# A change to a kernel

A Trainium2 kernel in Tile for eight cores. Each change is traced through the code before it is run; then its result is given, and at the end why.

## The inputs

From the reference program:

~~~python
kernel_name = 'mk_conv_preact_d1_conv_nhwc256_90a124'
_drawn_inputs = setup_float32
def setup_float32(seed: int = 0):
    np.random.seed(seed)
    _w = jnp.asarray
    def _rec_inputs():
        import jax
        import jax.numpy as jnp
        _gk = jax.random.key(0)
        x = -0.0003929 + 0.9999 * jax.random.normal(jax.random.fold_in(_gk, 1), (16, 64, 64, 256), jnp.float32)
        return x
    x = _rec_inputs()
    def _L0_conv_setup():
        import jax, jax.numpy as jnp
        import numpy as np
        B, H, W, C = (16, 64, 64, 256)
        key = jax.random.key(0)
        k1, k2, k3 = jax.random.split(key, 3)
        x = jax.random.normal(k1, (B, H, W, C), dtype=jnp.float32)
        W_qkv = jax.random.normal(k2, (C, 3 * C), dtype=jnp.float32) / np.sqrt(C)
        W_out = jax.random.normal(k3, (C, C), dtype=jnp.float32) / np.sqrt(C)
        b_out = jnp.zeros((C,), dtype=jnp.float32)
        return {'x': x, 'W_qkv': W_qkv, 'W_out': W_out, 'b_out': b_out}
    _L0_conv_all = _L0_conv_setup()
    _L0_conv_in = {k: v for k, v in _L0_conv_all.items() if k in ('W_qkv', 'W_out', 'b_out', )}
    del _L0_conv_all
    return {
        "x": x,
        "L0_conv_W_qkv": _L0_conv_in["W_qkv"],
        "L0_conv_W_out": _L0_conv_in["W_out"],
        "L0_conv_b_out": _L0_conv_in["b_out"],
    }
def setup_float32(seed=0):
    import zlib
    import numpy as np
    out = dict(_drawn_inputs(seed))
    spreads = {'L0_conv_b_out': (0.0, 0.1)}
    factors = {}
    for name, (base, spread) in spreads.items():
        noise = np.random.default_rng([zlib.crc32(name.encode()), seed]).standard_normal(out[name].shape)
        drawn = base * np.exp(spread * noise) if base else spread * noise
        out[name] = jnp.asarray(drawn.astype(out[name].dtype))
    for name, factor in factors.items():
        out[name] = (out[name] * factor).astype(out[name].dtype)
    return out
def setup_inputs():
    return {k: jnp.asarray(v).astype(jnp.bfloat16) for k, v in setup_float32(0).items()}
~~~

## The kernel

This version passes the check below.

~~~python
import re
import ml_dtypes
import numpy as np
from concourse import bass, mybir
from concourse.libnrt import PhysicalAddress, logical_to_physical_core_id
from concourse.replica_groups import get_dma_mask_from_physical
GROUPS = [list(range(8))]
WAVES = [4] * 8
LAND = 6
HALVES = 2
PIECES = tuple((i, i + 1) for i in range(7))
DEPTH = 4
BF = mybir.dt.bfloat16
F32 = mybir.dt.float32
ALU = mybir.AluOpType
ACTF = mybir.ActivationFunctionType
WARM = 15
LO, HI = 1e-20, 1e20
def _order():
    o = []
    text = """d0 warm tr00 tr01 x3 wa x3 sa0 s0 g0 tr10 x2 tr11 x3 d1 h100 bprep0 wb x2 w0 h101 b11 k00 sa1 k01 tr20 s1 g1 t00
        t01 send0 y0 d2 bprep1 w1 tr21 k10 bpreq0 b20 k11 b21 c00 c10 c20 ca0 t10 sa2 s2 g2 c30 t11 fh000 cb0 fh010 fh001
        send1 o000 bprep2 fh011 o001 f01 w2 z000 tr30 o010 k20 o011 z001 bpreq1 tr31 c01 c11 k21 h300 h301 c21 bpreq2 t20 h310 c31
        t21 send2 z010 z011 h311 sa3 ca1 cb1 f10 s3 g3 o10 f11 o11 tr40 bprep3 w3 c02 c12 z10 h400 tr41 h401"""
    last = len(WAVES) - 1
    for i in range(2, last + 1):
        p, n, q, u = i - 1, i + 1, i + 2, i + 3
        text += f" k{n}0" * (n <= last) + f" c0{i}" * (i > 2) + f" h{q}10 h{q}11 sa{q}" * (q <= last) + f" k{n}1" * (n <= last)
        text += f" c1{i}" * (i > 2) + " q" * (i == last) + f" s{q} g{q}" * (q <= last) + f" tr{u}0" * (u <= last)
        text += f" c2{i}" + f" bpreq{n} t{n}0" * (n <= last) + f" c3{i}" + f" t{n}1 send{n}" * (n <= last)
        text += f" h{u}00 h{u}01" * (u <= last) + f" z{p}1 ca{i} cb{i}" + f" bprep{q} w{q}" * (q <= last)
        text += f" f{i}0 o{i}0 f{i}1" + f" tr{u}1" * (u <= last) + f" o{i}1"
        text += f" z{i}0"
    text += f" v z{last}1 end"
    for s in text.split():
        m = re.fullmatch(r"(warm|end|wa|wb|sa|ca|cb|fh|send|bprep|bpreq|tr|c|[ktfodbxwhsgzyqvp])(\d*)", s)
        name, digits = m.groups()
        if name == "c":
            name, digits = "c" + digits[0], digits[1:]
        o.append((name, int(digits)) if name == "x" else (name, *(int(d) for d in digits)))
    return o
ORDER = _order()
def input_shard_spec():
    return {}
def _phys(arm, rank):
    chip0 = arm.logical - arm.logical % 8
    return logical_to_physical_core_id(chip0 + rank, arm.node_id_4, trn_type="TRN2")
def _fallback(tc, xrows, orows, *, ident, gmat, wqkv, wqT, wvo, wqs, bout, ones, ident2):
    nc = tc.nc
    X = mybir.AxisListType.X
    with (
        tc.sbuf_pool(name="fx", bufs=1) as fx,
        tc.sbuf_pool(name="fs", bufs=2) as fs,
        tc.psum_pool(name="fp", bufs=2) as fp,
        tc.psum_pool(name="fT", bufs=1) as fT,
        tc.For_i(0, 16, 1) as b,
    ):
        xt = fx.tile([128, 32, 258], BF, name="fxt")
        xT = fx.tile([128, 2, 4096], BF, name="fxT")
        kT = fx.tile([128, 2, 4096], F32, name="fkT")
        eT = fx.tile([128, 2, 4096], BF, name="feT")
        ex = fx.tile([128, 32, 256], BF, name="fex")
        res = fx.tile([128, 32, 256], BF, name="fres")
        nc.vector.memset(xt[:, :, 255:257], 1.0)
        nc.sync.dma_start(
            out=xt[:, :, 0:256], in_=xrows[bass.ds(b * 4096, 4096), :].rearrange("(p t) c -> p t c", t=32)
        )
        for j in range(32):
            ps = fp.tile([128, 2, 128], BF, name="fa")
            for cc in range(2):
                nc.tensor.transpose(ps[:, cc, :], xt[:, j, cc * 128 : (cc + 1) * 128], ident[:])
            nc.scalar.copy(xT[:, :, j * 128 : (j + 1) * 128], ps[:])
        bs = fs.tile([128, 2, 8, 6], F32, name="fbs")
        st = fs.tile([128, 2, 3], F32, name="fst")
        gst = fs.tile([128, 2, 3], F32, name="fgst")
        a = fs.tile([128, 2], F32, name="fa2")
        for cc in range(2):
            for h in range(8):
                nc.vector.bn_stats(bs[:, cc, h, :], xT[:, cc, h * 512 : (h + 1) * 512])
            nc.vector.bn_aggr(st[:, cc, 0:2], bs[:, cc, :, :].rearrange("p k s -> p (k s)"))
        nc.vector.tensor_tensor(st[:, :, 2], st[:, :, 0], st[:, :, 0], ALU.mult)
        ps = fp.tile([128, 2, 3], F32, name="fb")
        nc.tensor.matmul(
            ps[:].rearrange("p c s -> p (c s)"), lhsT=gmat[:], rhs=st[:].rearrange("p c s -> p (c s)"),
            start=True, stop=True,
        )
        nc.vector.tensor_copy(gst[:], ps[:])
        nc.vector.tensor_tensor(a[:], gst[:, :, 0], gst[:, :, 0], ALU.mult)
        nc.vector.tensor_tensor(a[:], gst[:, :, 2], a[:], ALU.subtract)
        nc.vector.tensor_tensor(a[:], gst[:, :, 1], a[:], ALU.add)
        nc.vector.tensor_scalar(a[:], a[:], 0.0, 1e-5, ALU.max, ALU.add)
        nc.scalar.activation(a[:], a[:], ACTF.Ln)
        nc.scalar.activation(a[:], a[:], ACTF.Exp, scale=-0.5)
        wk = fs.tile([128, 2, 256], BF, name="fwk")
        nm = fs.tile([128, 2], F32, name="fnm")
        mb = fs.tile([128, 2, 2], BF, name="fmb")
        bw = fs.tile([128, 2, 256], F32, name="fbw")
        nc.vector.tensor_scalar(nm[:], gst[:, :, 0], -1.0, None, ALU.mult)
        nc.vector.tensor_copy(mb[:, :, 0], gst[:, :, 0])
        nc.vector.tensor_scalar(mb[:, :, 1], mb[:, :, 0], -1.0, None, ALU.mult)
        for cc in range(2):
            nc.vector.tensor_scalar(wk[:, cc, :], wqkv[:, cc, 256:512], a[:, cc : cc + 1], None, ALU.mult)
            nc.vector.tensor_scalar(bw[:, cc, :], wqs[:], nm[:, cc : cc + 1], a[:, cc : cc + 1], ALU.mult, ALU.mult)
        mx = fs.tile([128, 2, 9], F32, name="fmx")
        for dc in range(2):
            for h in range(8):
                ps = fp.tile([128, 512], F32, name="fb")
                for cc in range(2):
                    nc.tensor.matmul(
                        ps[:], lhsT=wk[:, cc, dc * 128 : (dc + 1) * 128], rhs=xT[:, cc, h * 512 : (h + 1) * 512],
                        start=cc == 0, stop=cc == 1,
                    )
                nc.vector.tensor_copy(kT[:, dc, h * 512 : (h + 1) * 512], ps[:])
                nc.vector.reduce_max(mx[:, dc, h : h + 1], kT[:, dc, h * 512 : (h + 1) * 512], X)
            nc.vector.reduce_max(mx[:, dc, 8:9], mx[:, dc, 0:8], X)
            nc.vector.tensor_scalar(mx[:, dc, 8:9], mx[:, dc, 8:9], -1.0, None, ALU.mult)
            for h in range(8):
                nc.scalar.activation(
                    eT[:, dc, h * 512 : (h + 1) * 512], kT[:, dc, h * 512 : (h + 1) * 512], ACTF.Exp,
                    bias=mx[:, dc, 8:9],
                )
        for j in range(32):
            ps = fp.tile([128, 2, 128], BF, name="fa")
            for dc in range(2):
                nc.tensor.transpose(ps[:, dc, :], eT[:, dc, j * 128 : (j + 1) * 128], ident[:])
            nc.scalar.copy(ex[:, j, :].rearrange("p (d f) -> p d f", d=2), ps[:])
        rc = fs.tile([128, 2], F32, name="frc")
        tn = fs.tile([128, 2, 256], BF, name="ftn")
        for dc in range(2):
            T = fT.tile([128, 257], F32, name=f"fT{dc}")
            for j in range(32):
                nc.tensor.matmul(
                    T[:], lhsT=ex[:, j, dc * 128 : (dc + 1) * 128], rhs=xt[:, j, 0:257], start=j == 0, stop=j == 31
                )
            nc.vector.reciprocal(rc[:, dc : dc + 1], T[:, 256:257])
            nc.vector.tensor_scalar(tn[:, dc, :], T[:, 0:256], rc[:, dc : dc + 1], None, ALU.mult)
        rt = fs.tile([128, 2, 256], BF, name="frt")
        m2 = fs.tile([128, 2, 256], BF, name="fm2")
        bias = fs.tile([128, 256], F32, name="fbias")
        ps = fp.tile([128, 2, 256], F32, name="fb")
        for cc in range(2):
            for dc in range(2):
                nc.tensor.matmul(
                    ps[:, cc, :], lhsT=tn[:, dc, cc * 128 : (cc + 1) * 128], rhs=wqT[:, dc, :],
                    start=dc == 0, stop=dc == 1,
                )
        for cc in range(2):
            nc.vector.scalar_tensor_tensor(rt[:, cc, :], ps[:, cc, :], a[:, cc : cc + 1], bw[:, cc, :], ALU.mult, ALU.add)
        ps = fp.tile([128, 2, 256], F32, name="fb")
        for qc in range(2):
            for cc in range(2):
                nc.tensor.matmul(
                    ps[:, qc, :], lhsT=rt[:, cc, qc * 128 : (qc + 1) * 128], rhs=wvo[:, cc, :],
                    start=cc == 0, stop=cc == 1,
                )
        for qc in range(2):
            nc.vector.scalar_tensor_tensor(
                m2[:, qc, :], ps[:, qc, :], a[:, qc : qc + 1], ident2[:, qc, :], ALU.mult, ALU.add
            )
        ps = fp.tile([128, 256], F32, name="fb")
        nc.tensor.matmul(ps[:], lhsT=ones[0:1, 0:128], rhs=bout[:], start=True, stop=False)
        for i, rhs in ((0, ident2), (1, m2)):
            for qc in range(2):
                nc.tensor.matmul(
                    ps[:], lhsT=mb[:, qc, i : i + 1].to_broadcast([128, 128]), rhs=rhs[:, qc, :],
                    start=False, stop=i == 1 and qc == 1,
                )
        nc.scalar.copy(bias[:], ps[:])
        for j in range(32):
            ps = fp.tile([128, 256], F32, name="fb")
            for cc in range(2):
                nc.tensor.matmul(
                    ps[:], lhsT=xT[:, cc, j * 128 : (j + 1) * 128], rhs=m2[:, cc, :], start=cc == 0, stop=cc == 1
                )
            nc.vector.tensor_tensor(res[:, j, :], ps[:], bias[:], ALU.add)
        nc.sync.dma_start(
            out=orows[bass.ds(b * 4096, 4096), :].rearrange("(p t) c -> p t c", t=32), in_=res[:]
        )
def kernel(tc, ins, outs):
    nc = tc.nc
    x = ins["x"]
    out = outs[0]
    xrows = x.rearrange("b h w c -> (b h w) c")
    orows = out.rearrange("b h w c -> (b h w) c")
    pid = nc.sync.partition_id()
    gs = sorted({g for g in WAVES})
    ident_np = np.eye(128, dtype=np.float32).astype(ml_dtypes.bfloat16)
    g_np = np.kron(np.eye(16), np.ones((8, 8)) / 8.0).astype(np.float32)
    sel_np = np.zeros((8, 48, 4 * len(gs)), np.float32)
    for gi, g in enumerate(gs):
        for p in range(8):
            for r in range(8):
                if r // g == p // g:
                    for s in range(6):
                        sel_np[p, r * 6 + s, gi * 4 + s // 3 * 2 + min(s % 3, 1)] = 1.0 / g
    ident_d = nc.inline_tensor(ident_np, name="ident_c")
    g_d = nc.inline_tensor(g_np, name="gmat_c")
    sel_d = nc.inline_tensor(sel_np.reshape(8 * 48, 4 * len(gs)), name="sel_c")
    waves = []
    b0 = 0
    for g in WAVES:
        waves.append((g, b0, 4096 // g, 8 // g))
        b0 += 8 // g
    assert b0 == 16
    wave_first = []
    n = 0
    for g, b, n_w, nch in waves:
        wave_first.append(n)
        n += nch
    nw = len(waves)
    E = mybir.EngineType
    with tc.sbuf_pool(name="const", bufs=1) as cp:
        ident = cp.tile([128, 128], BF, name="ident")
        gmat = cp.tile([128, 128], F32, name="gmat")
        wqkv = cp.tile([128, 2, 768], BF, name="wqkv")
        wout = cp.tile([128, 2, 256], BF, name="wout")
        sel = cp.tile([48, 4 * len(gs)], F32, name="sel")
        bout = cp.tile([1, 256], BF, name="bout")
        ones = cp.tile([128, 512], BF, name="ones")
        ident2 = cp.tile([128, 2, 256], BF, name="ident2")
        wqT = cp.tile([128, 2, 256], BF, name="wqT")
        wvT = cp.tile([128, 2, 256], BF, name="wvT")
        wvo = cp.tile([128, 2, 256], BF, name="wvo")
        wqs = cp.tile([128, 256], F32, name="wqs")
        flag = cp.tile([1, 1], mybir.dt.int32, name="flag")
        with (
            tc.sbuf_pool(name="big", bufs=1) as bp,
            tc.sbuf_pool(name="xp", bufs=16) as xp,
            tc.sbuf_pool(name="xq", bufs=7) as xq,
            tc.sbuf_pool(name="wp", bufs=2) as wp,
            tc.sbuf_pool(name="ep", bufs=2) as ep,
            tc.sbuf_pool(name="op", bufs=4) as op,
            tc.psum_pool(name="pt", bufs=2) as pt,
            tc.psum_pool(name="pm", bufs=2) as pm,
            tc.psum_pool(name="pT", bufs=1) as pT,
        ):
            stl = [bp.tile([48, 128], F32, name=f"stl{w}") for w in range(nw)]
            tls = [
                bp.tile([128, g - 1, 2, 257], BF, name=f"tl{w}") if g > 1 else None
                for w, (g, b, n_w, nch) in enumerate(waves)
            ]
            lands = [bp.tile([128, 7, 1024], BF, name=f"land{i}") for i in range(LAND)]
            rland = bp.tile([128, 16], F32, name="rland")
            rall = bp.tile([128, 16], F32, name="rall")
            nc.gpsimd.memset(rland[:], 1.0)
            shared = [t[:] for t in (rland, *stl, *(t for t in tls if t is not None), *lands)]
            scratch = nc.dram_tensor("gate_scratch", [nw, 2], BF)
            xn, xT = [], []
            def load_chunk(w, k):
                g, b, n_w, nch = waves[w]
                t = xp.tile([128, 4, 258], BF, name="xn")
                nc.gpsimd.memset(t[:, :, 255:257], 1.0)
                src = xrows[bass.ds(pid * n_w + (b * 4096 + k * 512), 512), :]
                nc.sync.dma_start(out=t[:, :, 0:256], in_=src.rearrange("(p t) c -> p t c", t=4))
                xn.append(t)
            def load(i):
                if i == 0:
                    nc.scalar.dma_start(out=ident[:], in_=ident_d[:, :])
                    nc.scalar.dma_start(out=gmat[:], in_=g_d[:, :])
                    load_chunk(0, 0)
                    load_chunk(0, 1)
                    nc.sync.dma_start(out=wqkv[:], in_=ins["L0_conv_W_qkv"].rearrange("(c p) d -> p c d", p=128))
                    nc.sync.dma_start(out=sel[:], in_=sel_d[bass.ds(pid * 48, 48), :])
                    nc.sync.dma_start(out=wout[:], in_=ins["L0_conv_W_out"].rearrange("(c p) d -> p c d", p=128))
                    load_chunk(1, 0)
                    load_chunk(1, 1)
                    load_chunk(2, 0)
                    load_chunk(2, 1)
                    nc.sync.dma_start(out=bout[:], in_=ins["L0_conv_b_out"].rearrange("(o c) -> o c", o=1))
                    nc.gpsimd.memset(ident2[:], 0.0)
                    for c in range(2):
                        nc.gpsimd.tensor_copy(ident2[:, c, c * 128 : (c + 1) * 128], ident[:])
                else:
                    rest = [(w, k) for w in (range(3, 4) if i == 1 else range(4, nw)) for k in range(waves[w][3])]
                    for w, k in rest:
                        load_chunk(w, k)
            curT = []
            st_w = {}
            def new_T(first=False):
                T = [pT.tile([128, 512], F32, name=f"T{i}") for i in range(2)]
                if not first:
                    curT[:] = T
                    return T
                nc.tensor.matmul(
                    T[0][:, 257:512], lhsT=ones[:, 0:128], rhs=ones[:, 0:255], start=True, stop=True, skip_group_check=True
                )
                curT[:] = T
                return T
            def fill(n):
                for i in range(n):
                    nc.tensor.matmul(
                        curT[0][:, 257:512], lhsT=ones[:, 0:128], rhs=ones[:, 0:255], start=False, stop=True,
                        skip_group_check=True,
                    )
            def warm():
                nc.vector.memset(ones[:], 1.0)
                st_w[0] = {"T": new_T(True)}
                fill(WARM)
            def weights():
                for off, dst in ((0, wqT), (512, wvT)):
                    ps = pt.tile([128, 2, 256], BF, name="ptx")
                    for dc in range(2):
                        for cc in range(2):
                            nc.tensor.transpose(
                                ps[:, dc, cc * 128 : (cc + 1) * 128],
                                wqkv[:, cc, off + dc * 128 : off + (dc + 1) * 128],
                                ident[:],
                            )
                    nc.scalar.copy(dst[:], ps[:])
            def weights_b():
                ps = pt.tile([128, 2, 256], F32, name="ptx")
                for cc in range(2):
                    for ec in range(2):
                        nc.tensor.matmul(
                            ps[:, cc, :], lhsT=wvT[:, ec, cc * 128 : (cc + 1) * 128], rhs=wout[:, ec, :],
                            start=ec == 0, stop=ec == 1,
                        )
                nc.scalar.copy(wvo[:], ps[:])
                ps = pt.tile([128, 2, 256], F32, name="ptx")
                for dc in range(2):
                    nc.tensor.matmul(ps[:, 0, :], lhsT=ones[:, 0:128], rhs=wqT[:, dc, :], start=dc == 0, stop=dc == 1)
                nc.scalar.copy(wqs[:], ps[:, 0, :])
            bss = {}
            def tr(w, k):
                g, b, n_w, nch = waves[w]
                if k == 0:
                    bss[w] = wp.tile([128, 2, nch, 6], F32, name="bs")
                t = xn[wave_first[w] + k]
                tt = xq.tile([128, 2, 512], BF, name="xT")
                xT.append(tt)
                if w == 0:
                    for cc in range(2):
                        ps = pm.tile([128, 512], BF, name="mm") if k else pt.tile([128, 512], BF, name="ptx")
                        for j in range(4):
                            nc.tensor.transpose(
                                ps[:, j * 128 : (j + 1) * 128], t[:, j, cc * 128 : (cc + 1) * 128], ident[:]
                            )
                        nc.vector.bn_stats(bss[w][:, cc, k, :], ps[:])
                        nc.scalar.copy(tt[:, cc, :], ps[:])
                    return
                ps = pt.tile([128, 2, 512], BF, name="ptx")
                for j in range(4):
                    for cc in range(2):
                        nc.tensor.transpose(
                            ps[:, cc, j * 128 : (j + 1) * 128], t[:, j, cc * 128 : (cc + 1) * 128], ident[:]
                        )
                nc.scalar.copy(tt[:], ps[:])
            def bn_half(w, k, cc):
                nc.vector.bn_stats(bss[w][:, cc, k, :], xT[wave_first[w] + k][:, cc, :])
            def bn(w, k):
                tt = xT[wave_first[w] + k]
                for cc in range(2):
                    nc.vector.bn_stats(bss[w][:, cc, k, :], tt[:, cc, :])
            st_ps, st_x = {}, {}
            def stat_aggr(w):
                st = wp.tile([128, 2, 3], F32, name="st")
                for cc in range(2):
                    nc.vector.bn_aggr(st[:, cc, 0:2], bss[w][:, cc, :, :].rearrange("p k s -> p (k s)"))
                nc.vector.tensor_tensor(st[:, :, 2], st[:, :, 0], st[:, :, 0], ALU.mult)
                st_ps[w] = st
            def stat(w):
                st = st_ps[w]
                ps = curT[1][0:6, 260:388] if w not in (0, 2) else pm.tile([6, 128], F32, name="mm")
                nc.tensor.matmul(
                    ps[:], lhsT=st[:].rearrange("p c s -> p (c s)"), rhs=gmat[:], start=True, stop=True, skip_group_check=True
                )
                st_ps[w] = ps
            def stat_send(w):
                ps = st_ps[w]
                stx = wp.tile([6, 128], F32, name="stx")
                st_x[w] = stx
                nc.vector.tensor_copy(stx[:], ps[:])
                inc = cc_.remote_dma_broadcast_einops(
                    stl[w][:], stx[:], remote_sem=sem_st[w], repeat="R p f -> S (R p) f"
                )
                cc_.wait_inc(sem_st[w], inc, acquire=[stl[w][:]])
            def bprep(w):
                gi = gs.index(waves[w][0])
                ps = curT[1][:, 400:404].rearrange("p (c s) -> p c s", c=2) if w else pm.tile([128, 2, 2], F32, name="mm")
                nc.tensor.matmul(
                    ps[:].rearrange("p c s -> p (c s)"), lhsT=stl[w][:], rhs=sel[:, gi * 4 : gi * 4 + 4],
                    start=True, stop=True, skip_group_check=True,
                )
                gst = wp.tile([128, 2, 2], F32, name="gst")
                a = wp.tile([128, 2], F32, name="a")
                nc.vector.tensor_copy(gst[:], ps[:])
                nc.vector.tensor_tensor(a[:], gst[:, :, 0], gst[:, :, 0], ALU.mult)
                nc.vector.tensor_tensor(a[:], ps[:, :, 1], a[:], ALU.subtract)
                nc.vector.tensor_scalar(a[:], a[:], 0.0, 1e-5, ALU.max, ALU.add)
                nc.scalar.activation(a[:], a[:], ACTF.Ln)
                nc.scalar.activation(a[:], a[:], ACTF.Exp, scale=-0.5)
                st_w.setdefault(w, {}).update(gst=gst, a=a)
            def wscale(w):
                a = st_w[w]["a"]
                wk = wp.tile([128, 2, 256], BF, name="wk")
                for cc in range(2):
                    if w > 1:
                        nc.scalar.activation(wk[:, cc, :], wqkv[:, cc, 256:512], ACTF.Copy, scale=a[:, cc : cc + 1])
                    else:
                        nc.vector.tensor_scalar(wk[:, cc, :], wqkv[:, cc, 256:512], a[:, cc : cc + 1], None, ALU.mult)
                st_w[w]["wk"] = wk
            def bprep2(w):
                d = st_w[w]
                mb = wp.tile([128, 2, 2], BF, name="mb")
                bw = wp.tile([128, 2, 256], F32, name="bw")
                nm = wp.tile([128, 2], F32, name="nm")
                for cc in range(2):
                    nc.scalar.activation(nm[:, cc : cc + 1], d["gst"][:, cc, 0:1], ACTF.Copy, scale=d["a"][:, cc : cc + 1])
                nc.scalar.copy(mb[:, 0, :], d["gst"][:, :, 0])
                nc.scalar.activation(mb[:, 1, :], mb[:, 0, :], ACTF.Copy, scale=-1.0)
                for cc in range(2):
                    nc.scalar.activation(bw[:, cc, :], wqs[:], ACTF.Copy, scale=nm[:, cc : cc + 1])
                d.update(mb=mb, bw=bw)
            es = {}
            def kmm(w, k):
                tt, wk = xT[wave_first[w] + k], st_w[w]["wk"]
                kp = pm.tile([128, 4, 256], F32, name="mm")
                for j in range(4):
                    for cc in range(2):
                        nc.tensor.matmul(
                            kp[:, j, :], lhsT=tt[:, cc, j * 128 : (j + 1) * 128], rhs=wk[:, cc, :],
                            start=cc == 0, stop=cc == 1,
                        )
                e = ep.tile([128, 4, 256], BF, name="e")
                nc.scalar.activation(e[:], kp[:], ACTF.Exp)
                es[w, k] = e
            def tmm(w, k):
                nch = waves[w][3]
                if k == 0:
                    if w:
                        st_w[w]["T"] = new_T()
                T, e, t = st_w[w]["T"], es[w, k], xn[wave_first[w] + k]
                for j in range(4):
                    for dc in range(2):
                        nc.tensor.matmul(
                            T[dc][:, 0:257], lhsT=e[:, j, dc * 128 : (dc + 1) * 128], rhs=t[:, j, 0:257],
                            start=k == 0 and j == 0, stop=k == nch - 1 and j == 3,
                            skip_group_check=True,
                        )
            def done_T(w):
                cc_.wait_inc(
                    sem_lt[w], 16, acquire_for_writing=[st_w[w]["tx"][:]], block_collective=True
                )
            def tsend(w):
                g = waves[w][0]
                T, tl = st_w[w]["T"], tls[w]
                if g == 1:
                    return
                tx = wp.tile([128, 2, 257], BF, name="tx")
                nc.vector.tensor_copy(tx[:, 0, :], T[0][:, 0:257])
                nc.scalar.copy(tx[:, 1, :], T[1][:, 0:257])
                for arm in tc.SwitchCoreId([E.Pool], n=256):
                    r = arm.logical % 8
                    base = r - r % g
                    dsts, mask = [], 0xFFFF
                    for d in range(1, g):
                        ph = _phys(arm, base + ((r - base) ^ d))
                        pa = PhysicalAddress.from_phys(ph, node_id=arm.node_id_4)
                        mask &= get_dma_mask_from_physical(arm.pa.phys, ph)
                        dsts.append(bass.Dst(tl[:, d - 1, :, :], rid=pa.rid, pnc=pa.pnc, write_sem=sem_t[w].sem))
                    assert mask == 0xFFFF
                    cc_.remote_dma_fused(
                        [bass.RemoteDMATransfer(dma_engine_mask=mask, src=tx[:], dsts=dsts)], local_sem=sem_lt[w]
                    )
                    if w:
                        done_T(w - 1)
                cc_.wait_inc(sem_t[w], 16 * (g - 1), acquire=[tl[:]])
                st_w[w]["tx"] = tx
            def c0(w):
                d, tl = st_w[w], tls[w]
                dsum = wp.tile([128, 2, 1], F32, name="dsum")
                nc.vector.reduce_sum(
                    dsum[:, :, 0], tl[:, :, :, 256:257].rearrange("p i d o -> p d (i o)"), mybir.AxisListType.X
                )
                nc.vector.tensor_tensor(dsum[:], dsum[:], d["tx"][:, :, 256:257], ALU.add)
                nc.vector.reciprocal(rall[:, 2 * w : 2 * w + 2], dsum[:, :, 0])
            def c1(w):
                g = waves[w][0]
                d = st_w[w]
                tl = tls[w]
                rc = rall[:, 2 * w : 2 * w + 2]
                tn = wp.tile([128, 2, 256], BF, name="tn")
                d["tn"] = tn
                T = pt.tile([128, 2, 256], F32, name="ptx")
                for dc in range(2):
                    for i in range(g):
                        nc.tensor.matmul(
                            T[:, dc, :], lhsT=ident[:], rhs=d["tx"][:, dc, 0:256] if i == 0 else tl[:, i - 1, dc, 0:256],
                            start=i == 0, stop=i == g - 1,
                        )
                for dc in range(2):
                    nc.vector.tensor_scalar(tn[:, dc, :], T[:, dc, :], rc[:, dc : dc + 1], None, ALU.mult)
            def c2(w):
                d = st_w[w]
                ps = pt.tile([128, 2, 256], F32, name="ptx")
                rt = wp.tile([128, 2, 256], BF, name="rt")
                for cc in range(2):
                    for dc in range(2):
                        nc.tensor.matmul(
                            ps[:, cc, :], lhsT=d["tn"][:, dc, cc * 128 : (cc + 1) * 128], rhs=wqT[:, dc, :],
                            start=dc == 0, stop=dc == 1,
                        )
                for cc in range(2):
                    nc.vector.scalar_tensor_tensor(
                        rt[:, cc, :], ps[:, cc, :], d["a"][:, cc : cc + 1], d["bw"][:, cc, :], ALU.mult, ALU.subtract
                    )
                d["rt"] = rt
            def c3(w):
                d = st_w[w]
                ps = pt.tile([128, 2, 256], F32, name="ptx")
                for qc in range(2):
                    for cc in range(2):
                        nc.tensor.matmul(
                            ps[:, qc, :], lhsT=d["rt"][:, cc, qc * 128 : (qc + 1) * 128], rhs=wvo[:, cc, :],
                            start=cc == 0, stop=cc == 1,
                        )
                m2 = wp.tile([128, 2, 256], BF, name="m2")
                for qc in range(2):
                    nc.vector.scalar_tensor_tensor(
                        m2[:, qc, :], ps[:, qc, :], d["a"][:, qc : qc + 1], ident2[:, qc, :], ALU.mult, ALU.add
                    )
                d["m2"] = m2
            def c4a(w):
                d = st_w[w]
                mb = d["mb"]
                ps = pt.tile([128, 256], F32, name="ptx")
                nc.tensor.matmul(ps[:], lhsT=ones[0:1, 0:128], rhs=bout[:], start=True, stop=False)
                for qc in range(2):
                    nc.tensor.matmul(ps[:], lhsT=mb[:, 0, qc : qc + 1].to_broadcast([128, 128]), rhs=ident2[:, qc, :], start=False, stop=False)
                d["bp"] = ps
            def c4b(w):
                d = st_w[w]
                mb, m2, ps = d["mb"], d["m2"], d["bp"]
                for qc in range(2):
                    nc.tensor.matmul(ps[:], lhsT=mb[:, 1, qc : qc + 1].to_broadcast([128, 128]), rhs=m2[:, qc, :], start=False, stop=qc == 1)
                bias = wp.tile([128, 1, 256], F32, name="bias")
                nc.scalar.copy(bias[:, 0, :], ps[:])
                d["bias"] = bias
            def rsend():
                for arm in tc.SwitchCoreId([E.Pool], n=256):
                    r = arm.logical % 8
                    if r == 0:
                        cc_.wait_entry_barrier(synchronizes=[rland[:]])
                        cc_.wait_inc(sem_r, 8, acquire=[rland[:]])
                    elif r == 4:
                        root = _phys(arm, 0)
                        mask = get_dma_mask_from_physical(arm.pa.phys, root)
                        if mask == 0xFFFF:
                            mask = 0xAAAA
                        pa = PhysicalAddress.from_phys(root, node_id=arm.node_id_4)
                        cc_.remote_dma(
                            rland[:], rall[:], remote_sem=sem_r, pid=pa.pnc, routing_id=pa.rid, dma_engine_mask=mask,
                            local_sem=sem_lr,
                        )
            def verify():
                ok = bp.tile([128, 2, 16], F32, name="ok")
                oks = bp.tile([128, 1], F32, name="oks")
                onef = bp.tile([128, 1], F32, name="onef")
                nc.vector.memset(onef[:], 1.0)
                for i, t in enumerate((rall, rland)):
                    nc.vector.tensor_scalar(ok[:, i, :], t[:], HI, None, ALU.is_le)
                    nc.vector.scalar_tensor_tensor(ok[:, i, :], t[:], LO, ok[:, i, :], ALU.is_ge, ALU.mult)
                nc.vector.reduce_sum(oks[:], ok[:].rearrange("p i w -> p (i w)"), mybir.AxisListType.X)
                ps = pt.tile([1, 1], F32, name="ptx")
                nc.tensor.matmul(ps[:], lhsT=oks[:], rhs=onef[:], start=True, stop=True)
                nc.vector.tensor_scalar(flag[:], ps[:], 4095.5, None, ALU.is_lt)
                st_w["flag"] = nc.values_load(flag[0:1, 0:1], min_val=0, max_val=1)
            fps = {}
            mines = []
            def parts(i):
                return 2 if i < HALVES else 1
            def done_o(i):
                cc_.wait_inc(sem_lo[i], 8 * parts(i), acquire_for_writing=[mines[i][:]], block_collective=True)
            def end():
                for arm in tc.SwitchCoreId([E.Pool], n=256):
                    done_T(nw - 1)
                    if arm.logical % 8 == 4:
                        cc_.wait_inc(sem_lr, 8, acquire_for_writing=[rall[:]], block_collective=True)
                    if arm.logical % 8:
                        done_o(14)
                        done_o(15)
            def fin(w, k):
                g, b, n_w, nch = waves[w]
                d = st_w[w]
                tt = xT[wave_first[w] + k]
                fp = pm.tile([128, 4, 256], F32, name="mm")
                for j in range(4):
                    for cc in range(2):
                        nc.tensor.matmul(
                            fp[:, j, :], lhsT=tt[:, cc, j * 128 : (j + 1) * 128], rhs=d["m2"][:, cc, :],
                            start=cc == 0, stop=cc == 1,
                        )
                fps[w, k] = fp
            def fin_half(w, cc, h):
                tt = xT[wave_first[w]]
                if cc == 0:
                    fps[w, 0, h] = pm.tile([128, 2, 256], F32, name="mm")
                for j in (2 * h, 2 * h + 1):
                    nc.tensor.matmul(
                        fps[w, 0, h][:, j % 2, :], lhsT=tt[:, cc, j * 128 : (j + 1) * 128], rhs=st_w[w]["m2"][:, cc, :],
                        start=cc == 0 and j % 2 == 0, stop=cc == 1, skip_group_check=True,
                    )
            def out_chunk(w, k, h=0):
                i = wave_first[w] + k
                nh = parts(i)
                if h == 0:
                    mines.append(op.tile([128, 1024], BF, name="mine"))
                mine, land = mines[i], lands[i % LAND]
                fp = fps[w, k, h][:] if (w, k, h) in fps else fps[w, k][:, h * 4 // nh : (h + 1) * 4 // nh, :]
                n = 1024 // nh
                cols = slice(h * n, (h + 1) * n)
                nc.vector.tensor_tensor(
                    mine[:, cols].rearrange("p (t c) -> p t c", c=256), fp,
                    st_w[w]["bias"][:].to_broadcast([128, 4 // nh, 256]), ALU.add,
                )
                s = sem_o[i] if h == 0 else sem_p[i]
                if i >= LAND:
                    up = cc_.remote_sem_update_broadcast(sem_f[i - LAND], release=[land[:]])
                    cc_.wait_inc(
                        sem_f[i - LAND], up.ins.remote_sem_inc(), acquire_for_writing=[land[:]], block_collective=True
                    )
                for arm in tc.SwitchCoreId([E.Pool], n=256):
                    r = arm.logical % 8
                    if r == 0:
                        cc_.wait_entry_barrier(synchronizes=[land[:, :, cols]])
                        cc_.wait_inc(s, 7 * 8, acquire=[land[:, :, cols]])
                        continue
                    root = _phys(arm, 0)
                    mask = get_dma_mask_from_physical(arm.pa.phys, root)
                    if mask == 0xFFFF:
                        mask = 0x5555 if r % 2 else 0xAAAA
                    pa = PhysicalAddress.from_phys(root, node_id=arm.node_id_4)
                    cc_.remote_dma(
                        land[:, r - 1, cols], mine[:, cols], remote_sem=s, pid=pa.pnc, routing_id=pa.rid,
                        dma_engine_mask=mask, local_sem=sem_lo[i],
                    )
                    if i >= 2:
                        done_o(i - 2)
                if h == nh - 1:
                    with tc.If(pid == 0):
                        paced(
                            nc.sync.dma_start(
                                out=region(w, k)[:, 0:1, :], in_=mine[:].rearrange("p (o f) -> p o f", o=1)
                            )
                        )
            def region(w, k):
                g, b, n_w, nch = waves[w]
                return orows[b * 4096 : b * 4096 + 8 * n_w, :].rearrange(
                    "(r k p t) c -> k p r (t c)", r=8, k=nch, p=128, t=4
                )[k]
            def gate(w):
                nc.sync.dma_start(out=scratch[w : w + 1, :], in_=st_w[w]["tx"][0:1, 0, 0:2])
            stores = []
            def paced(store):
                if len(stores) >= DEPTH:
                    tc.add_manual_dep(
                        store.ins, stores[-DEPTH],
                        mybir.DependencyInfo(mybir.DependencyClass.Sync, mybir.DependencyReason.DATA),
                        reason="bounded store queue",
                    )
                stores.append(store.ins.name)
            def store_land(w, k, h=0):
                i = wave_first[w] + k
                n = 1024 // parts(i)
                cols = slice(h * n, (h + 1) * n)
                with tc.If(pid == 0):
                    for p0, p1 in PIECES[:: parts(i)]:
                        p1 = min(p0 + parts(i), 7)
                        paced(
                            nc.sync.dma_start(
                                out=region(w, k)[:, p0 + 1 : p1 + 1, cols], in_=lands[i % LAND][:, p0:p1, cols]
                            )
                        )
            nc.scalar.preload_act_table_set("natural_log_exp_and_others")
            n_f = 16 - LAND
            with (
                tc.collective(replica_groups=GROUPS, shared_outs=shared, sems=3 * nw + 34 + n_f + 7) as cc_,
                tc.manual_schedule(engines={E.PE, E.DVE, E.Activation, E.Pool, E.SP}),
            ):
                sem_st = cc_.sems[0:nw]
                sem_t = cc_.sems[nw : 2 * nw]
                sem_o = cc_.sems[2 * nw : 2 * nw + 16]
                sem_f = cc_.sems[2 * nw + 16 : 2 * nw + 16 + n_f]
                sem_lo = cc_.sems[2 * nw + 16 + n_f : 2 * nw + 32 + n_f]
                sem_lt = cc_.sems[2 * nw + 32 + n_f : 3 * nw + 32 + n_f]
                sem_r, sem_lr, *sem_p = cc_.sems[3 * nw + 32 + n_f :]
                for name, *args in ORDER:
                    {"d": load, "warm": warm, "tr": tr, "b": bn, "x": fill, "w": wscale, "sa": stat_aggr, "s": stat, "g": stat_send, "wa": weights, "wb": weights_b, "h": bn_half, "bprep": bprep, "bpreq": bprep2,
                     "k": kmm, "t": tmm, "send": tsend, "c0": c0, "c1": c1, "c2": c2, "c3": c3, "ca": c4a, "cb": c4b, "fh": fin_half, "f": fin,
                     "o": out_chunk, "z": store_land, "y": gate, "end": end, "q": rsend, "v": verify}[name](*args)
        with tc.If(st_w["flag"] != 0):
            _fallback(
                tc, xrows, orows, ident=ident, gmat=gmat, wqkv=wqkv, wqT=wqT, wvo=wvo, wqs=wqs, bout=bout, ones=ones,
                ident2=ident2,
            )
~~~

## The check

Each version is built for the chip and then run in the instruction-level simulator with its race detector on. The run must end, and the outputs must be finite and agree with the reference within bounds. A version can fail by a data race, a semaphore race, a deadlock, NaN or inf, wrong values, a read of memory that it has not written, or a refusal by the build. The simulator fills memory that was never written with NaN and refuses most reads of bytes that still belong to an earlier tile. Tile gives a tile its slot at its first write; tiles of one tag take their slots in the order in which the code first writes them, while other ready work may be reordered; a deadlock over slots is found when the kernel is built. The race detector takes semaphore waits and drains, with what follows from them, as order. Queue order serves between TensorE's matmuls and transposes, except in the row-tile case below; on another engine it does not order a compute instruction's write after an earlier compute instruction's read, whatever the distance. It also counts as data races, when nothing orders them, two engines on one PSUM bank and 32-partition quadrant, reads included; two matmuls from different row tiles of one tiling mode into one bank and quadrant; and two Pool instructions in which different Q7 cores both read or both write the same 16 partitions, the cores being counted from each operand's start partition. A wait on an engine's compute instruction covers its earlier compute instructions. Most reads of SBUF or PSUM bytes last written under another tensor's name are refused, padding included.

## Change 1, to the kernel above

~~~diff
--- before.py
+++ after.py
@@ -7,7 +7,7 @@
 GROUPS = [list(range(8))]
 WAVES = [4] * 8
 LAND = 6
-HALVES = 2
+HALVES = 4
 PIECES = tuple((i, i + 1) for i in range(7))
 DEPTH = 4
 BF = mybir.dt.bfloat16
@@ -37,7 +37,13 @@
         name, digits = m.groups()
         if name == "c":
             name, digits = "c" + digits[0], digits[1:]
-        o.append((name, int(digits)) if name == "x" else (name, *(int(d) for d in digits)))
+        args = tuple(int(d) for d in digits)
+        if name == "x":
+            args = (int(digits),)
+        if name in ("o", "z") and len(args) == 2 and 2 * args[0] + args[1] < HALVES:
+            o += [(name, *args, 0), (name, *args, 1)]
+        else:
+            o.append((name, *args))
     return o
 ORDER = _order()
 def input_shard_spec():
~~~

### Trace

1. Hunks. `HALVES = 4`: `parts(i)` gives 2 for chunks 0..3 instead of 0..1; this touches `mine`/`land` columns, `sem_o`, `sem_p`, `sem_lo`, the `done_o` amounts, and the stores of chunks 2 and 3. The `_order` hunk: two-digit `o`/`z` entries with 2*w+k < 4 become two entries with h = 0 and h = 1.

2. Does the parser rewrite the right entries? `o000`, `o001`, `o010`, `o011` and the matching `z` carry three digits, so `len(args) == 2` leaves them alone. `o10`, `o11` and `z10` come from the text; `z11` comes from `z{p}1` at i=2 with p=1. Each becomes a pair. `o20` gives 4 < 4, false, and stays single. `x` keeps its integer. The `c` names are not `o` or `z`. All halves of chunks 0..3 are covered exactly once.

3. Shapes for chunk 2 (w=1, k=0), nh=2, n=512. `f10` sets `fps[1, 0]` as [128,4,256]; `(1,0,h)` is not a key, so h=0 takes rows 0:2 and h=1 rows 2:4. The bias broadcast is [128,2,256], and `mine[:, cols]` viewed as (t c) is 2 by 256. These agree. `mines.append` runs only at h=0, so `mines[2]` is the right index. Both DVE reads of that PSUM tile precede the next use of its slot by tile tracking.

4. Semaphore supply: the count is 3*8+34+10+7 = 75; `sem_r, sem_lr, *sem_p` starts at index 66, leaving 7 for `sem_p`. Indices 2 and 3 exist. Receive side: for h=0 `sem_o[2]` takes 7*8 = 56, for h=1 `sem_p[2]` takes 56, one wait each on core 0. Balanced.

5. Stores: `PIECES[::2]` starts at 0, 2, 4, 6, with `p1 = min(p0 + 2, 7)`; planes 0..6 are covered, output rows 1..7, columns by half. Root row 0 is stored at `h == nh - 1`, after both halves of `mine` are written. The region is tiled completely.

6. Lands 2 and 3 are next written by chunks 8 and 9, whose `remote_sem_update_broadcast(sem_f[i - LAND], release=[land[:]])` comes after `z10` and `z11` in ORDER. `i >= LAND` is false for chunks 2 and 3, so that block is not repeated by halves.

7. Sender side. `if i >= 2: done_o(i - 2)` stands inside the arm loop with no test of h. Before, only chunks 0 and 1 came in halves, and both skip it, so `sem_lo[i]` was waited once per sending core. Now the run on core 1 is: chunk 0, two `remote_dma` with `local_sem=sem_lo[0]`, 8 each, total 16. Chunk 2 h=0: `done_o(0)` waits 8*2 = 16. Chunk 2 h=1: `done_o(0)` again asks 16 on the same semaphore. Chunk 3 does likewise with `sem_lo[1]`.

8. Can the second wait be met? The two sends of chunk 0 are the only increments of `sem_lo[0]`; nothing later uses it. If `wait_inc` is an absolute compare with 16, the repeat is harmless. If it consumes or counts further increments, as its name and argument `inc` suggest, a second 16 needs 32 in all and only 16 arrive. Its body is left out. The accounting in the printed lines pairs every wait with exactly the increments made: 16*(g-1) for `sem_t`, 8*parts for `sem_lo`, and `end` collects chunks 14 and 15. The same wait is also written in every sending arm with the same amount, which fits a runtime count as well as an absolute one.

9. Later waits: `done_o(2)` runs at chunk 4 for 8*2 = 16, matching the two sends of chunk 2, and `done_o(3)` at chunk 5. The `mine` pool of four hands chunk 2's slot to chunk 6, after that wait. Nothing else is unbalanced.

10. Weighing: parsing, shapes, `sem_p`, stores and land reuse hold. The one fault is the doubled `done_o(0)` on cores 1..7 at chunk 2's second half. Under a consuming wait, Pool on seven cores stops there, core 0 never gets `sem_p[2]` to 56, and the run cannot end, on every schedule. The forecast is a deadlock; a pass remains possible only if the wait compares an absolute value.

Verdict before the run: it deadlocks (chance of passing: 22 in 100).

### Result

The version deadlocked.

~~~text
concourse.bass_interp.DeadlockException: Deadlock detected!
 Core 3 deadlocked waiting for Sem177 (DVE_88), sem=102 is_ge 208 in instruction I-15102
 Core 3 deadlocked waiting for Sem143 (collective_42_88), sem=16 is_ge 32 in instruction I-20326
~~~

## Trying a fix

Steps 7 and 8 found it. Core 3's second line, `collective_42_88` at 16 against 32, fits `sem_lo[0]`, index 2*8+16+10 = 42: 8*2 increments, announced twice by `done_o(i - 2)`. Its DVE line, 102 against 208, likely follows. One announcement per chunk is needed.

~~~diff
--- before.py
+++ after.py
@@ -641,5 +641,5 @@
                         dma_engine_mask=mask, local_sem=sem_lo[i],
                     )
-                    if i >= 2:
+                    if i >= 2 and h == 0:
                         done_o(i - 2)
                 if h == nh - 1:
~~~

With the test of `h`, chunks 2 to 15 announce `sem_lo[0]` to `sem_lo[13]` once each, and `end` adds 14 and 15, so every count matches its sends. The wait still precedes the reuse of each `mine` slot, chunk 4 being the first. Stores, `sem_p` and land planes follow the pattern of chunks 0 and 1. The remaining risk is an ordering fault in the halved chunks 2 and 3 that the deadlock hid. Chance of passing: 88 in 100.

The patched version passed the check.

The pass confirms that one `done_o(i - 2)` per chunk is enough and that no ordering fault stood behind the deadlock in the simulator; the patched version was not run on a chip. The patch cures the fault: each sending arm now declares 16 once against the 16 increments. It gives up nothing of the change, since chunks 2 and 3 still go out in halves, and the code shows no other place to mend.

## Why change 1 failed

The rule is that, along one core's path through the arms, the counts declared by `wait_inc` on one semaphore add up, call by call, where step 8 had left an absolute compare open; the message's 32 shows it. In the original kernel `HALVES = 2` protected the line: only chunks 0 and 1 came in halves, and both fail `i >= 2`. A chip would be harmed too: the Trainium skill's page on debugging hangs lists unsatisfiable semaphore waits as a cause of a kernel hang (not run).

The trace in hindsight. The forecast was right, and the pass of the patched version agrees with it. Steps 7 and 8 decided it. Step 8 left open whether the wait compares an absolute value, since the body of `wait_inc` is not printed, and chose the adding reading by inference; the first run settles that. Step 10 names chunk 2's second half rightly but is false in a detail: "core 0 never gets `sem_p[2]` to 56". In each sending arm the `remote_dma` of the second half stands before `done_o(i - 2)`, so those sends are not held by the second wait; the sends held are the later ones, from chunk 3 on, and `sem_o[3]` is the first of those semaphores that cannot reach 56. Step 10 also calls the doubled `done_o(0)` the one fault, although step 7 had found the same fault on `sem_lo[1]` at chunk 3.

To carry over. When a change makes a block run more often per item, recount every wait declared inside it against the increments that feed its semaphore, including waits that belong to an earlier item such as `done_o(i - 2)`.
